# A change to a kernel

A Trainium2 kernel in Tile. Each change is traced through the code before it is run; then its result is given, and at the end why.

## The inputs

The reference program's inputs, by name, type and shape:

~~~text
x: float32 [32, 64, 128]
ctx_1024: float32 [32, 1601, 128]
mask_BxS2_bk0: bool [32, 1601]
L0_xattn_ln_x_g: float32 [128]
L0_xattn_ln_x_b: float32 [128]
L0_xattn_ln_l_g: float32 [128]
L0_xattn_ln_l_b: float32 [128]
L0_xattn_Wq: float32 [128, 1024]
L0_xattn_Wkv: float32 [128, 2048]
L0_xattn_Wout: float32 [1024, 128]
L0_xattn_ln_o_g: float32 [128]
L0_xattn_ln_o_b: float32 [128]
L0_attn_Wq: float32 [128, 128]
L0_attn_bq: float32 [128]
L0_attn_Wk: float32 [128, 128]
L0_attn_bk: float32 [128]
L0_attn_Wv: float32 [128, 128]
L0_attn_bv: float32 [128]
L0_attn_Wo: float32 [128, 128]
L0_attn_bo: float32 [128]
L0_attn_slopes: float32 [16]
L0_ffn_clip_x: float32 [1]
L0_ffn_clip_down: float32 [1]
L0_ffn_w_gate: float32 [352, 128]
L0_ffn_w_up: float32 [352, 128]
L0_ffn_w_down: float32 [128, 352]
~~~

## The kernel

This version passes the check below. Parts that the changes do not touch are left out, as marked.

~~~python
from contextlib import ExitStack
import concourse.bass as bass
import concourse.tile as tile
from concourse import bass_isa, mybir
from concourse.masks import make_identity
from concourse._compat import with_exitstack
FP = mybir.dt.float32
U8 = mybir.dt.uint8
I32 = mybir.dt.int32
AF = mybir.ActivationFunctionType
ALU = mybir.AluOpType
AX = mybir.AxisListType
PSUM = bass.MemoryType.PSUM
P = 128
D = 128
B = 32
SL = 64
NP = B // 2
S2 = 1601
SW = 448
H = 16
E = 64
HD = D // H
FI = 352
EPS = 1e-5
BIG = 1e30
MAGIC = 12582912.0
QMAX = 127.0
@with_exitstack
def perceiver_layer(
    ctx: ExitStack,
    tc: tile.TileContext,
    x, context, mask,
    ln_x_g, ln_x_b, ln_l_g, ln_l_b, wq, wkv, wout, ln_o_g, ln_o_b,
    swq, sbq, swk, sbk, swv, sbv, swo, sbo, slopes,
    clip_x, clip_down, w_gate, w_up, w_down,
    out,
):
    nc = tc.nc
    xf = x.rearrange("b i d -> (b i) d").rearrange("(t p) d -> p t d", p=P)
# ... lines 41 to 49 stand in the diff
        return ps_m.tile([P, 512], FP, tag="m", name="bank_m")
    def bank_s():
# ... lines 52 to 59 stand in the diff
    with tc.tile_pool(name="look", bufs=1) as look:
        mk = look.tile([B, S2], U8, name="mk")
        nc.sync.dma_start(out=mk, in_=mask)
        any_ = look.tile([B, 1], FP, name="any_")
        nc.vector.tensor_reduce(any_, mk[:, : S2 - SW], AX.X, ALU.max)
        bt = bank_t()
        nc.tensor.transpose(bt[:1, :B], any_, ident[:B, :B])
        nc.vector.tensor_reduce(early, bt[:1, :B], AX.X, ALU.max)
    wide = nc.values_load(
        early, min_val=0, max_val=1,
        skip_runtime_bounds_check_because="the maximum of a boolean tensor",
    )
    x1 = const.tile([P, NP, D], FP, name="x1")
    for t4 in range(0, NP, 4):
        nc.sync.dma_start(out=x1[:, t4 : t4 + 4, :], in_=xf[:, t4 : t4 + 4, :])
    def row(ap, n=D, name=None):
        r = const.tile([P, n], FP, name=name, tag=name)
        nc.gpsimd.dma_start(out=r, in_=ap.partition_broadcast(P))
        return r
    gl_r, bl_r = row(ln_l_g, name="gl_r"), row(ln_l_b, name="bl_r")
    gx_r, bx_r = row(ln_x_g, name="gx_r"), row(ln_x_b, name="bx_r")
    go_r, bo_r = row(ln_o_g, name="go_r"), row(ln_o_b, name="bo_r")
    sbv_r, sbo_r = row(sbv, name="sbv_r"), row(sbo, name="sbo_r")
    slo_r = row(slopes, H, name="slo_r")
    sbq_c = const.tile([P, 1], FP, name="sbq_c")
    nc.gpsimd.dma_start(out=sbq_c, in_=sbq.unsqueeze(1))
    sbk_c = const.tile([P, 1], FP, name="sbk_c")
    nc.gpsimd.dma_start(out=sbk_c, in_=sbk.unsqueeze(1))
    def per_tile(st, n):
        return st.unsqueeze(2).to_broadcast([P, n, D])
    def per_col(r, n):
        return r.unsqueeze(1).to_broadcast([P, n, D])
    def normalise(dst, src, n, sq, eng):
        mean = small.tile([P, n], FP, tag=f"mean{n}", name="mean")
        nc.vector.tensor_reduce(mean, src, AX.X, ALU.add)
        nc.vector.tensor_scalar_mul(mean, mean, 1.0 / D)
        eng.tensor_tensor(dst, src, per_tile(mean, n), ALU.subtract)
        nc.scalar.activation(sq, dst, AF.Square)
        rstd = small.tile([P, n], FP, tag=f"rstd{n}", name="rstd")
        nc.vector.tensor_reduce(rstd, sq, AX.X, ALU.add)
        nc.vector.tensor_scalar(rstd, rstd, 1.0 / D, EPS, ALU.mult, ALU.add)
        nc.gpsimd.tensor_tensor(rstd, rstd, mhalf[:, :n], ALU.pow)
        eng.tensor_tensor(dst, dst, per_tile(rstd, n), ALU.mult)
    def affine(dst, n, g, b, eng):
        eng.tensor_tensor(dst, dst, per_col(g, n), ALU.mult)
        eng.tensor_tensor(dst, dst, per_col(b, n), ALU.add)
    turn = [0]
    def evacuate(dst, src):
        turn[0] ^= 1
        if turn[0]:
# ... lines 110 to 122 stand in the diff
    lnT = const.tile([P, NP, P], FP, name="lnT")
    ln = const.tile([P, NP, D], FP, name="ln")
    with tc.tile_pool(name="prep", bufs=1) as prep:
        wq_sb = prep.tile([P, 8, P], FP, name="wq_sb")
        nc.sync.dma_start(out=wq_sb, in_=wq.rearrange("d (c f) -> d c f", f=P))
        wkv_sb = prep.tile([P, 16, P], FP, name="wkv_sb")
        nc.sync.dma_start(out=wkv_sb, in_=wkv.rearrange("d (c f) -> d c f", f=P))
        wout_sb = prep.tile([P, 8, D], FP, name="wout_sb")
        nc.sync.dma_start(out=wout_sb, in_=wout.rearrange("(c f) d -> f c d", f=P))
        sw_sb = prep.tile([P, 4, D], FP, name="sw_sb")
        for j, w in enumerate((swq, swk, swv, swo)):
            nc.sync.dma_start(out=sw_sb[:, j, :], in_=w)
        wqT = prep.tile([P, 8, D], FP, name="wqT")
        wkvT = prep.tile([P, 16, D], FP, name="wkvT")
        for c in range(0, 8, 4):
            transposed(wqT[:, c : c + 4, :], [wq_sb[:, c + j, :] for j in range(4)])
        for c in range(0, 16, 4):
            transposed(wkvT[:, c : c + 4, :], [wkv_sb[:, c + j, :] for j in range(4)])
        transposed(swT, [sw_sb[:, j, :] for j in range(4)])
        for dst, left, loff, right, scale in (
            (a_sb, wqT, 0, wkvT, E ** -0.5),
            (b_sb, wkvT, 8, wout_sb, 1.0),
        ):
            for g in range(2):
                for par in range(2):
                    pm = bank_m().rearrange("p (j c) -> p j c", c=D)
                    rows = slice(E * par, E * par + E)
                    for j in range(4):
                        nc.tensor.matmul(
                            pm[:, j, :],
                            lhsT=left[rows, loff + 4 * g + j, :],
                            rhs=right[rows, 4 * g + j, :],
                            start=True,
                            stop=True,
                        )
                    view = dst.rearrange("p (g j r) c -> p g r j c", g=2, r=2)[:, g, par]
                    nc.vector.tensor_scalar_mul(view, pm, scale)
        sq = prep.tile([P, NP, D], FP, name="sq_x")
        lat = prep.tile([P, NP, D], FP, name="lat")
        normalise(lat, x1, NP, sq, nc.vector)
        normalise(ln, lat, NP, sq, nc.vector)
        affine(ln, NP, gl_r, bl_r, nc.gpsimd)
        for t in range(0, NP, 4):
            transposed(lnT[:, t : t + 4, :], [ln[:, t + j, :] for j in range(4)])
    blk = const.tile([P, H], FP, name="blk")
    nc.gpsimd.memset(blk, 1.0)
    nc.gpsimd.affine_select(
        out=blk, in_=blk, compare_op=ALU.is_ge, fill=0.0, base=0,
        pattern=[[-HD, H]], channel_multiplier=1,
    )
    nc.gpsimd.affine_select(
# ... lines 174 to 193 stand in the diff
        )
    bias = const.tile([P, H, SL], FP, name="bias")
    nc.gpsimd.tensor_tensor(
        bias,
        dist.unsqueeze(1).to_broadcast([P, H, SL]),
        slo_r.unsqueeze(2).to_broadcast([P, H, SL]),
        ALU.mult,
    )
# ... lines 202 to 223 stand in the diff
                out=r[:, 1 : 1 + nt, :],
                in_=context[b, lo : lo + nt * P].rearrange("(p n) d -> p n d", n=nt),
# ... lines 226 to 235 stand in the diff
                ad[:, SL:P], m[:, :SL], BIG, -BIG, ALU.mult, ALU.add
            )
            nc.gpsimd.tensor_scalar(
                ad[:, P : P + nt * P].rearrange("q (n p) -> q n p", p=P),
                m[:, lo:hi].rearrange("q (p n) -> q n p", n=nt),
                BIG, -BIG, ALU.mult, ALU.add,
            )
            if rest:
# ... lines 244 to 283 stand in the diff
                ps = bank_s()
                nc.tensor.matmul(
                    ps[:, : e - k], lhsT=w, rhs=xTs[b][:, k:e], start=True, stop=True
                )
                nc.vector.tensor_tensor_reduce(
                    out=s[:, k:e], in0=ps[:, : e - k], in1=addend[b % 2][:, k:e],
                    scale=-1.0, scalar=3e38 if j == 0 else low[:, j - 1 : j],
                    op0=ALU.add, op1=ALU.min, accum_out=low[:, j : j + 1],
                )
            den = small.tile([P, 1], FP, tag="den", name="den")
            nc.scalar.activation(
                s, s, AF.Exp, bias=low[:, len(pieces) - 1 :], scale=-1.0, accum_out=den
            )
# ... lines 297 to 308 stand in the diff
                bt = bank_t().rearrange("p (j c) -> p j c", c=P)
                for j in range(n, e):
                    nc.tensor.transpose(bt[:, j - n, :], s[:, j * P : (j + 1) * P], ident)
                nc.scalar.copy(pT[:, n:e, cols], bt[:, : e - n, :])
            if rest:
# ... lines 314 to 474 stand in the diff
    with ExitStack() as fctx:
        ff = fctx.enter_context(tc.tile_pool(name="ff", bufs=1))
        fw = fctx.enter_context(tc.tile_pool(name="fw", bufs=2))
        widths = [min(P, FI - c * P) for c in range((FI + P - 1) // P)]
        NC = len(widths)
        def quantise(dst, src, tmp, rs, s):
            nc.vector.tensor_scalar(tmp, src, rs, QMAX, ALU.mult, ALU.min)
            nc.vector.tensor_scalar(tmp, tmp, -QMAX - 1.0, MAGIC, ALU.max, ALU.add)
            nc.vector.tensor_scalar(dst, tmp, MAGIC, s, ALU.subtract, ALU.mult)
        def weight(dst, src, w):
            s = small.tile([P, 1], FP, tag="ws", name="ws")
            nc.vector.tensor_reduce(s[:w], src, AX.X, ALU.max, apply_absolute_value=True)
            nc.vector.tensor_scalar_mul(s[:w], s[:w], 1.0 / QMAX)
            rs = small.tile([P, 1], FP, tag="wrs", name="wrs")
            nc.vector.reciprocal(rs[:w], s[:w])
            tmp = fw.tile([P, FI], FP, tag="wtmp", name="wtmp")
            quantise(dst, src, tmp[:w, : src.shape[1]], rs[:w], s[:w])
        guT = ff.tile([P, 2, FI], FP, name="guT")
        for k, w_ in enumerate((w_gate, w_up)):
            for c, w in enumerate(widths):
                nat = fw.tile([P, D], FP, tag="nat", name="nat")
                nc.sync.dma_start(out=nat[:w], in_=w_[c * P : c * P + w, :])
                qd = fw.tile([P, D], FP, tag="qd", name="qd")
                weight(qd[:w], nat[:w], w)
                transposed(guT[:, k, c * P : c * P + w].unsqueeze(1), [qd[:w]])
        dn = ff.tile([P, FI], FP, name="dn")
        nc.sync.dma_start(out=dn, in_=w_down)
        weight(dn, dn, P)
        dnT = ff.tile([P, NC, D], FP, name="dnT")
        for c, w in enumerate(widths):
            bt = bank_t()
            nc.tensor.transpose(bt[:w, :D], dn[:, c * P : c * P + w], ident)
            evacuate(dnT[:w, c, :], bt[:w, :D])
        def act_scale(clip, mx, name):
            cl = ff.tile([P, 1], FP, name=f"cl_{name}", tag=f"cl_{name}")
            nc.sync.dma_start(out=cl, in_=clip.partition_broadcast(P))
            nc.scalar.activation(cl, cl, AF.Sigmoid)
            s = ff.tile([P, 1], FP, name=f"s_{name}", tag=f"s_{name}")
            nc.gpsimd.partition_all_reduce(s, mx, P, bass_isa.ReduceOp.max)
            nc.vector.tensor_tensor(s, s, cl, ALU.mult)
            nc.vector.tensor_scalar_mul(s, s, 1.0 / QMAX)
            rs = ff.tile([P, 1], FP, name=f"rs_{name}", tag=f"rs_{name}")
            nc.vector.reciprocal(rs, s)
            return s, rs
        xl = ff.tile([P, NP, D], FP, name="xl3")
        sq = ff.tile([P, NP, D], FP, name="sq3")
        normalise(xl, x1, NP, sq, nc.vector)
        mx = ff.tile([P, 1], FP, name="mx")
        nc.vector.tensor_reduce(mx, xl, AX.XY, ALU.max, apply_absolute_value=True)
        s_x, rs_x = act_scale(clip_x, mx, "x")
        quantise(xl, xl, sq, rs_x, s_x)
        xqT = ff.tile([P, NP, P], FP, name="xqT")
        for t in range(0, NP, 4):
            transposed(xqT[:, t : t + 4, :], [xl[:, t + j, :] for j in range(4)])
        TB = 512
        NB = NP * P // TB
        hT = [
            ff.tile([P, NC, TB], FP, name=f"hT{i}", tag=f"hT{i}") for i in range(NB)
        ]
        mxs = ff.tile([P, NB * NC], FP, name="mxs")
        nc.gpsimd.memset(mxs, 0.0)
        for i in range(NB):
            rhs = xqT[:, 4 * i : 4 * i + 4, :].rearrange("p t c -> p (t c)")
            for c, w in enumerate(widths):
                ps = [bank_s(), bank_s()]
                for k in range(2):
                    nc.tensor.matmul(
                        ps[k][:w, :], lhsT=guT[:, k, c * P : c * P + w], rhs=rhs,
                        start=True, stop=True,
                    )
                h = hT[i][:w, c, :]
                sg = fw.tile([P, TB], FP, tag="sg", name="sg")
                nc.scalar.activation(sg[:w], ps[0][:w, :], AF.Sigmoid)
                nc.vector.tensor_tensor(sg[:w], sg[:w], ps[0][:w, :], ALU.mult)
                nc.vector.tensor_tensor(h, sg[:w], ps[1][:w, :], ALU.mult)
                nc.vector.tensor_reduce(
                    mxs[:w, i * NC + c : i * NC + c + 1], h, AX.X, ALU.max,
                    apply_absolute_value=True,
                )
        mxh = ff.tile([P, 1], FP, name="mxh")
        nc.vector.tensor_reduce(mxh, mxs, AX.X, ALU.max)
        s_h, rs_h = act_scale(clip_down, mxh, "h")
        for i in range(NB):
# ... lines 558 to 561 left out
            for j in range(4):
                pm = bank_m()
                for c, w in enumerate(widths):
                    nc.tensor.matmul(
                        pm[:, :D], lhsT=hT[i][:w, c, j * P : (j + 1) * P], rhs=dnT[:w, c, :],
                        start=(c == 0), stop=(c == NC - 1),
                    )
                nc.vector.tensor_tensor(y[:, j, :], x1[:, 4 * i + j, :], pm[:, :D], ALU.add)
# ... lines 570 to 578 left out
_OUTS = [((B, SL, D), "float32")]
def kernel(**inputs):
# ... lines 581 to 586 left out
    arrays, args = {}, []
    for name in _INS:
        a = _np.ascontiguousarray(inputs[name])
        arrays[f"in_{name}_dram"] = a
        args.append(nc.dram_tensor(f"in_{name}_dram", a.shape, _mybir.dt.from_np(a.dtype), kind="ExternalInput").ap())
    for i, (shape, dtype) in enumerate(_OUTS):
        dt = _mybir.dt.from_np(_np.dtype(dtype))
        args.append(nc.dram_tensor(f"out_{i}_dram", shape, dt, kind="ExternalOutput").ap())
    with _tile.TileContext(nc) as tc:
        perceiver_layer(tc, *args)
    r = _run(nc, [arrays], core_ids=[0])
    got = tuple(r.results[0][f"out_{i}_dram"] for i in range(len(_OUTS)))
    return got[0]
~~~

## The check

Each version is built for the chip and then run in the instruction-level simulator with its race detector on. The run must end, and the outputs must be finite and agree with the reference within bounds. A version can fail by a data race, a semaphore race, a deadlock, NaN or inf, wrong values, a read of memory that it has not written, or a refusal by the build. The simulator fills memory that was never written with NaN and refuses most reads of bytes that still belong to an earlier tile. Tile gives a tile its slot at its first write; tiles of one tag take their slots in the order in which the code first writes them, while other ready work may be reordered; a deadlock over slots is found when the kernel is built.

## Change 1, to the kernel above

~~~diff
--- before.py
+++ after.py
@@ -41,9 +41,9 @@
     of = out.rearrange("b i d -> (b i) d").rearrange("(t p) d -> p t d", p=P)
     const = ctx.enter_context(tc.tile_pool(name="const", bufs=1))
     small = ctx.enter_context(tc.tile_pool(name="small", bufs=4))
-    ps_s = ctx.enter_context(tc.tile_pool(name="ps_s", bufs=4, space=PSUM))
+    ps_s = ctx.enter_context(tc.tile_pool(name="ps_s", bufs=3, space=PSUM))
     ps_t = ctx.enter_context(tc.tile_pool(name="ps_t", bufs=2, space=PSUM))
-    ps_m = ctx.enter_context(tc.tile_pool(name="ps_m", bufs=2, space=PSUM))
+    ps_m = ctx.enter_context(tc.tile_pool(name="ps_m", bufs=3, space=PSUM))
     def bank_t():
         return ps_t.tile([P, 512], FP, tag="t", name="bank_t")
     def bank_m():
@@ -52,8 +52,6 @@
         return ps_s.tile([P, 512], FP, tag="s", name="bank_s")
     ident = const.tile([P, P], FP, name="ident")
     make_identity(nc, ident)
-    ones = const.tile([P, P], FP, name="ones")
-    nc.gpsimd.memset(ones, 1.0)
     mhalf = const.tile([P, NP], FP, name="mhalf")
     nc.gpsimd.memset(mhalf, -0.5)
     early = const.tile([1, 1], I32, name="early")
@@ -110,13 +108,13 @@
             nc.scalar.copy(dst, src)
         else:
             nc.vector.tensor_copy(dst, src)
-    def transposed(dst, srcs):
+    def transposed(dst, srcs, copy=None):
         n = len(srcs)
         w = srcs[0].shape[0]
         bt = bank_t().rearrange("p (j c) -> p j c", c=P)
         for j, s in enumerate(srcs):
             nc.tensor.transpose(bt[:, j, :w], s, ident[:w, :w])
-        evacuate(dst, bt[:, :n, :w])
+        (copy or evacuate)(dst, bt[:, :n, :w])
     a_sb = const.tile([P, H, D], FP, name="a_sb")
     b_sb = const.tile([P, H, D], FP, name="b_sb")
     swT = const.tile([P, 4, D], FP, name="swT")
@@ -174,20 +172,11 @@
         out=blk, in_=blk, compare_op=ALU.is_ge, fill=0.0, base=HD - 1,
         pattern=[[HD, H]], channel_multiplier=-1,
     )
-    vblk = const.tile([P, H // 2, D], FP, name="vblk")
-    nc.gpsimd.memset(vblk, 1.0)
+    blk8 = const.tile([P, H // 2], FP, name="blk8")
+    nc.gpsimd.tensor_tensor(blk8, blk[:, : H // 2], blk[:, H // 2 :], ALU.add)
     dist = const.tile([P, SL], FP, name="dist")
     for r in range(2):
         half = slice(r * SL, (r + 1) * SL)
-        nc.gpsimd.affine_select(
-            out=vblk[half], in_=vblk[half], compare_op=ALU.is_ge, fill=0.0, base=-HD * r,
-            pattern=[[-2 * HD, H // 2], [1, D]], channel_multiplier=0,
-        )
-        nc.gpsimd.affine_select(
-            out=vblk[half], in_=vblk[half], compare_op=ALU.is_ge, fill=0.0,
-            base=HD * r + HD - 1,
-            pattern=[[2 * HD, H // 2], [-1, D]], channel_multiplier=0,
-        )
         nc.gpsimd.iota(
             dist[half], pattern=[[1, SL]], base=0, channel_multiplier=-1,
             allow_small_or_imprecise_dtypes=True,
@@ -202,22 +191,30 @@
     def attention(actx, name, sc):
         keep = actx.enter_context(tc.tile_pool(name=f"keep{name}", bufs=1))
         two = actx.enter_context(tc.tile_pool(name=f"two{name}", bufs=2))
-        one = actx.enter_context(tc.tile_pool(name=f"one{name}", bufs=1))
         first = S2 - sc
         nt, rest = divmod(sc - SL, P)
         n_all = 1 + nt + (rest > 0)
         sk = SL + sc
         rows = [P] * (1 + nt) + [rest] * (rest > 0)
-        xns = [keep.tile([P, n_all, D], FP, name=f"xn{i}", tag=f"xn{i}") for i in range(2)]
+        narrow = sk <= 512
+        NX = 3 if narrow else 2
+        xns = [keep.tile([P, n_all, D], FP, name=f"xn{i}", tag=f"xn{i}") for i in range(NX)]
         addend = [keep.tile([P, sk], FP, name=f"addend{i}", tag=f"addend{i}") for i in range(2)]
+        vxs = [
+            keep.tile([P, H // 2, 2, 2, HD + 1], FP, name=f"vx{i}", tag=f"vx{i}") for i in range(2)
+        ]
+        for x_ in xns:
+            nc.gpsimd.memset(x_[:SL, 0, :], 0.0)
+            if rest:
+                nc.gpsimd.memset(x_[:, 1 + nt, :], 0.0)
         for i in range(2):
-            nc.gpsimd.memset(xns[i][:SL, 0, :], 0.0)
-            if rest:
-                nc.gpsimd.memset(xns[i][:, 1 + nt, :], 0.0)
             nc.gpsimd.memset(addend[i][:, :SL], 0.0)
-        masks, xTs, qTs, oTs = {}, {}, {}, {}
+            nc.gpsimd.memset(vxs[i], 0.0)
+            for r in range(2):
+                nc.gpsimd.memset(vxs[i][r * SL : (r + 1) * SL, :, :, r, HD:], 1.0)
+        masks, xTs, qTs, oTs, probs, pTs = {}, {}, {}, {}, {}, {}
         def load(b):
-            r = xns[b % 2]
+            r = xns[b % NX]
             nc.sync.dma_start(out=r[SL:, 0, :], in_=context[b, first : first + SL])
             lo = first + SL
             nc.sync.dma_start(
@@ -226,10 +223,30 @@
             )
             if rest:
                 nc.sync.dma_start(out=r[:rest, 1 + nt, :], in_=context[b, S2 - rest :])
-            m = one.tile([P, sc], U8, tag="mask", name=f"mask{b}")
+            m = two.tile([P, sc], U8, tag="mask", name=f"mask{b}")
             nc.sync.dma_start(out=m, in_=mask[b, first:].partition_broadcast(P))
             masks[b] = m
+        def rstd_of(mv, n):
+            rstd = small.tile([P, n], FP, tag=f"rstd{n}{name}", name="rstd")
+            nc.vector.tensor_scalar_add(rstd, mv[:, :, 1], EPS)
+            nc.gpsimd.tensor_tensor(rstd, rstd, mhalf[:, :n], ALU.pow)
+            return rstd
         def prepare(b):
+            xn = xns[b % NX]
+            st = small.tile([P, n_all, 6], FP, tag=f"st{name}", name="st")
+            mv = small.tile([P, n_all, 2], FP, tag=f"mv{name}", name="mv")
+            for n in range(n_all):
+                nc.vector.bn_stats(out=st[:, n, :], in_=xn[:, n, :])
+                nc.vector.bn_aggr(out=mv[:, n, :], in_=st[:, n, :])
+            rstd = rstd_of(mv, n_all)
+            for n in range(n_all):
+                nc.vector.tensor_scalar(
+                    xn[:, n, :], xn[:, n, :], mv[:, n, 0:1], rstd[:, n : n + 1],
+                    ALU.subtract, ALU.mult,
+                )
+            affine(xn, n_all, gx_r, bx_r, nc.gpsimd)
+            t, u = divmod(b, 2)
+            nc.sync.dma_start(out=xn[:SL, 0, :], in_=ln[u * SL : (u + 1) * SL, t, :])
             m, ad = masks.pop(b), addend[b % 2]
             lo, hi = SL, SL + nt * P
             nc.gpsimd.tensor_scalar(
@@ -244,40 +261,33 @@
                 nc.gpsimd.tensor_scalar(
                     ad[:, P + nt * P :], m[:, hi:], BIG, -BIG, ALU.mult, ALU.add
                 )
-            xn = xns[b % 2]
-            sq = two.tile([P, n_all, D], FP, tag="sqx", name=f"sq{b}", bufs=1)
-            normalise(xn, xn, n_all, sq, nc.gpsimd)
-            affine(xn, n_all, gx_r, bx_r, nc.gpsimd)
-            t, u = divmod(b, 2)
-            nc.sync.dma_start(out=xn[:SL, 0, :], in_=ln[u * SL : (u + 1) * SL, t, :])
         def keys_T(b):
-            xn = xns[b % 2]
+            xn = xns[b % NX]
             xT = two.tile([P, sk], FP, tag="xT", name=f"xT{b}")
             view = xT[:, : (1 + nt) * P].rearrange("p (n c) -> p n c", c=P)
             for n in range(0, 1 + nt, 4):
                 e = min(n + 4, 1 + nt)
-                transposed(view[:, n:e, :], [xn[:, j, :] for j in range(n, e)])
+                transposed(view[:, n:e, :], [xn[:, j, :] for j in range(n, e)], nc.scalar.copy)
             if rest:
                 transposed(xT[:, (1 + nt) * P :].unsqueeze(1), [xn[:rest, 1 + nt, :]])
             xTs[b] = xT
-        def queries(t):
-            qT = two.tile([P, 2, H, SL], FP, tag="qT", name=f"qT{t}")
-            for h4 in range(0, H, 4):
-                pm = bank_m()
-                for j in range(4):
-                    nc.tensor.matmul(
-                        pm[:, j * P : (j + 1) * P], lhsT=a_sb[:, h4 + j, :], rhs=lnT[:, t, :],
-                        start=True, stop=True,
-                    )
-                evacuate(
-                    qT[:, :, h4 : h4 + 4, :].rearrange("p u h i -> p h u i"),
-                    pm.rearrange("p (h u i) -> p h u i", h=4, u=2),
-                )
-            qTs[t] = qT
+        def queries(t, h4):
+            if h4 == 0:
+                qTs[t] = two.tile([P, 2, H, SL], FP, tag="qT", name=f"qT{t}")
+            pm = bank_m()
+            for j in range(4):
+                nc.tensor.matmul(
+                    pm[:, j * P : (j + 1) * P], lhsT=a_sb[:, h4 + j, :], rhs=lnT[:, t, :],
+                    start=True, stop=True,
+                )
+            evacuate(
+                qTs[t][:, :, h4 : h4 + 4, :].rearrange("p u h i -> p h u i"),
+                pm.rearrange("p (h u i) -> p h u i", h=4, u=2),
+            )
         def logits(b, c):
             t, u = divmod(b, 2)
             w = qTs[t][:, u, 2 * c : 2 * c + 2, :].rearrange("p h i -> p (h i)")
-            s = two.tile([P, sk], FP, tag="s", name=f"s{b}_{c}", bufs=3 if sk <= 512 else 2)
+            s = two.tile([P, sk], FP, tag="s", name=f"s{b}_{c}", bufs=4 if narrow else 2)
             pieces = [(k, min(k + 512, sk)) for k in range(0, sk, 512)]
             low = small.tile([P, len(pieces)], FP, tag=f"low{name}", name="low")
             for j, (k, e) in enumerate(pieces):
@@ -297,12 +307,12 @@
             rden = small.tile([P, 1], FP, tag="rden", name="rden")
             nc.vector.reciprocal(rden, den)
             nc.vector.tensor_scalar_mul(s, s, rden)
-            return (s,)
-        group = {}
-        def attend(b, c, s):
+            probs[b, c] = s
+        def turned(b, c):
+            s = probs.pop((b, c))
             if c % 2 == 0:
-                group["pT"] = two.tile([P, n_all, 2 * P], FP, tag="pT", name=f"pT{b}_{c}")
-            pT = group["pT"]
+                pTs[b, c] = two.tile([P, n_all, 2 * P], FP, tag="pT", name=f"pT{b}_{c}")
+            pT = pTs[b, c - c % 2]
             cols = slice((c % 2) * P, (c % 2 + 1) * P)
             for n in range(0, 1 + nt, 4):
                 e = min(n + 4, 1 + nt)
@@ -314,161 +324,205 @@
                 bt = bank_t()
                 nc.tensor.transpose(bt[:rest, :P], s[:, (1 + nt) * P :], ident)
                 evacuate(pT[:rest, 1 + nt, cols], bt[:rest, :P])
-            if c % 2 == 0:
-                return
+        def attend(b, c):
             t, u = divmod(b, 2)
-            if c == 1 and u == 0:
-                oTs[t] = one.tile([P, H, 2, SL], FP, tag="oT", name=f"oT{t}", bufs=2 if sk <= 512 else 1)
+            if c == 0 and u == 0:
+                oTs[t] = two.tile(
+                    [P, H, 2, SL], FP, tag="oT", name=f"oT{t}", bufs=2 if narrow else 1
+                )
+            pT = pTs.pop((b, c))
             po = bank_m()
-            xn = xns[b % 2]
+            xn = xns[b % NX]
             for n, k in enumerate(rows):
                 nc.tensor.matmul(
                     po[:, : 2 * P], lhsT=xn[:k, n, :], rhs=pT[:k, n, :],
                     start=(n == 0), stop=(n == n_all - 1),
                 )
-            h0 = 2 * (c - 1)
             nc.vector.tensor_copy(
-                oTs[t][:, h0 : h0 + 4, u, :], po[:, : 2 * P].rearrange("p (h i) -> p h i", i=SL)
+                oTs[t][:, 2 * c : 2 * c + 4, u, :],
+                po[:, : 2 * P].rearrange("p (h i) -> p h i", i=SL),
             )
         def norm1(dst, src):
-            sq1 = two.tile([P, 1, D], FP, tag="sq1", name="sq1")
-            normalise(dst, src, 1, sq1, nc.vector)
-        def project(t):
-            oT = oTs.pop(t)
-            pm = bank_m()
-            for h in range(H):
+            st = small.tile([P, 1, 6], FP, tag="st1", name="st1")
+            nc.vector.bn_stats(out=st[:, 0, :], in_=src)
+            mv = small.tile([P, 1, 2], FP, tag="mv1", name="mv1")
+            nc.vector.bn_aggr(out=mv[:, 0, :], in_=st[:, 0, :])
+            rstd = rstd_of(mv, 1)
+            nc.vector.tensor_scalar(dst, src, mv[:, 0, 0:1], rstd, ALU.subtract, ALU.mult)
+        own = {}
+        def project(t, half):
+            if half == 0:
+                own[t] = bank_m()
+            pm, oT = own[t], oTs[t]
+            for h in range(8 * half, 8 * half + 8):
                 nc.tensor.matmul(
                     pm[:, :D], lhsT=oT[:, h].rearrange("p u i -> p (u i)"), rhs=b_sb[:, h, :],
                     start=(h == 0), stop=(h == H - 1),
                 )
-            o = two.tile([P, 1, D], FP, tag="o", name=f"o{t}")
-            nc.vector.tensor_copy(o[:, 0, :], pm[:, :D])
-            norm1(o, o)
-            affine(o, 1, go_r, bo_r, nc.vector)
-            nc.vector.tensor_tensor(x1[:, t, :], x1[:, t, :], o[:, 0, :], ALU.add)
-        own = {}
+            if half == 0:
+                return
+            oTs.pop(t)
+            o = two.tile([P, D], FP, tag="o", name=f"o{t}")
+            norm1(o, pm[:, :D])
+            nc.vector.tensor_tensor(o, o, go_r, ALU.mult)
+            nc.vector.tensor_tensor(o, o, bo_r, ALU.add)
+            nc.vector.tensor_tensor(x1[:, t, :], x1[:, t, :], o, ALU.add)
+            xl = two.tile([P, D], FP, tag="xl", name=f"xl{t}")
+            norm1(xl, x1[:, t, :])
+            own[t] = xl
+        def self_T(t):
+            xlT = two.tile([P, P], FP, tag="xlT", name=f"xlT{t}")
+            transposed(xlT.unsqueeze(1), [own[t]], nc.scalar.copy)
+            own[t] = xlT
         def self_qkv(t):
-            xl = two.tile([P, 1, D], FP, tag="xl", name=f"xl{t}")
-            norm1(xl, x1[:, t : t + 1, :])
-            xlT = two.tile([P, P], FP, tag="xlT", name=f"xlT{t}")
-            transposed(xlT.unsqueeze(1), [xl[:, 0, :]])
+            xlT = own[t]
             pm = bank_m()
             nc.tensor.matmul(pm[:, :P], lhsT=swT[:, 0, :], rhs=xlT, start=True, stop=True)
             nc.tensor.matmul(pm[:, P : 2 * P], lhsT=swT[:, 1, :], rhs=xlT, start=True, stop=True)
+            pv = pm[:, 2 * P :]
+            for u in range(2):
+                nc.tensor.matmul(
+                    pv[:, u * D : (u + 1) * D],
+                    lhsT=xlT[:, u * SL : (u + 1) * SL].unsqueeze(1).to_broadcast([P, 2, SL]),
+                    rhs=swT[:, 2, :], start=True, stop=True,
+                )
             qk = two.tile([P, 2, P], FP, tag="qk", name=f"qk{t}")
+            nc.scalar.activation(qk[:, 1, :], pm[:, P : 2 * P], AF.Identity, bias=sbk_c)
             nc.vector.tensor_scalar(
                 qk[:, 0, :], pm[:, :P], sbq_c, HD ** -0.5, ALU.add, ALU.mult
             )
-            nc.vector.tensor_scalar_add(qk[:, 1, :], pm[:, P : 2 * P], sbk_c)
-            pv = bank_m()
+            kx = []
             for u in range(2):
-                for r in range(2):
+                k_ = two.tile([P, H // 2, SL], FP, tag="kx", name=f"kx{t}_{u}")
+                nc.gpsimd.tensor_tensor(
+                    k_,
+                    qk[:, 1, u * SL : (u + 1) * SL].unsqueeze(1).to_broadcast([P, H // 2, SL]),
+                    blk8.unsqueeze(2).to_broadcast([P, H // 2, SL]),
+                    ALU.mult,
+                )
+                kx.append(k_)
+            for r in range(2):
+                half = slice(r * SL, (r + 1) * SL)
+                nc.vector.tensor_tensor(
+                    vxs[t % 2][half, :, :, r, :HD],
+                    pv[half].rearrange("p (u j r d) -> p r j u d", u=2, r=2, d=HD)[:, r],
+                    sbv_r[half].rearrange("p (j r d) -> p r j d", r=2, d=HD)[:, r]
+                    .unsqueeze(2).to_broadcast([SL, H // 2, 2, HD]),
+                    ALU.add,
+                )
+            own[t] = qk, kx
+        def self_softmax(t):
+            qk, kx = own[t]
+            ps = [bank_s(), bank_s()]
+            for g in range(2):
+                half = slice(g * SL, (g + 1) * SL)
+                for u in range(2):
                     nc.tensor.matmul(
-                        pv[r * SL : (r + 1) * SL, u * D : (u + 1) * D],
-                        lhsT=xlT[:, u * SL : (u + 1) * SL], rhs=swT[:, 2, :],
+                        ps[g][u * SL : (u + 1) * SL, :],
+                        lhsT=qk[half, 0, u * SL : (u + 1) * SL],
+                        rhs=kx[u][half].rearrange("p h k -> p (h k)"),
                         start=True, stop=True,
                     )
-            v = two.tile([P, 2, D], FP, tag="v", name=f"v{t}")
-            nc.vector.tensor_tensor(
-                v, pv[:, : 2 * D].rearrange("p (u d) -> p u d", d=D), per_col(sbv_r, 2), ALU.add
-            )
-            kx, vx = [], []
-            for u in range(2):
-                k_ = two.tile([P, H, SL], FP, tag="kx", name=f"kx{t}_{u}")
-                nc.gpsimd.tensor_tensor(
-                    k_,
-                    qk[:, 1, u * SL : (u + 1) * SL].unsqueeze(1).to_broadcast([P, H, SL]),
-                    blk.unsqueeze(2).to_broadcast([P, H, SL]),
-                    ALU.mult,
-                )
-                kx.append(k_)
-                v_ = two.tile([P, H // 2, D], FP, tag="vx", name=f"vx{t}_{u}")
-                nc.gpsimd.tensor_tensor(v_, vblk, per_col(v[:, u, :], H // 2), ALU.mult)
-                vx.append(v_)
-            own[t] = qk, kx, vx
-        def self_softmax(t):
-            qk, kx, vx = own.pop(t)
-            ps = [bank_s(), bank_s()]
-            for u in range(2):
-                kf = kx[u].rearrange("p h k -> p (h k)")
-                for half in range(2):
-                    nc.tensor.matmul(
-                        ps[half][u * SL : (u + 1) * SL, :],
-                        lhsT=qk[:, 0, u * SL : (u + 1) * SL],
-                        rhs=kf[:, half * 512 : (half + 1) * 512],
-                        start=True, stop=True,
-                    )
-            p = one.tile([P, H, SL], FP, tag="p", name=f"p{t}")
-            for half in range(2):
-                hs = slice(half * 8, half * 8 + 8)
+            p = two.tile([P, H, SL], FP, tag="p", name=f"p{t}", bufs=1)
+            for g in range(2):
+                hs = slice(g * 8, g * 8 + 8)
                 nc.vector.tensor_tensor(
-                    p[:, hs], ps[half].rearrange("p (h k) -> p h k", k=SL), bias[:, hs], ALU.add
+                    p[:, hs], ps[g].rearrange("p (h k) -> p h k", k=SL), bias[:, hs], ALU.add
                 )
             stat = small.tile([P, H], FP, tag="stat", name="stat")
             nc.vector.tensor_reduce(stat, p, AX.X, ALU.max)
-            wide = stat.unsqueeze(2).to_broadcast([P, H, SL])
-            nc.vector.tensor_tensor(p, p, wide, ALU.subtract)
+            nc.gpsimd.tensor_tensor(
+                p, p, stat.unsqueeze(2).to_broadcast([P, H, SL]), ALU.subtract
+            )
             nc.scalar.activation(p, p, AF.Exp)
-            tot = small.tile([P, H], FP, tag="tot", name="tot")
-            nc.vector.tensor_reduce(tot, p, AX.X, ALU.add)
-            nc.vector.reciprocal(tot, tot)
-            nc.gpsimd.tensor_tensor(
-                p, p, tot.unsqueeze(2).to_broadcast([P, H, SL]), ALU.mult
-            )
-            own[t] = p, vx
-        def self_out(t):
-            p, vx = own.pop(t)
-            pf = p.rearrange("p h k -> p (h k)")
-            pT = one.tile([P, H // 2, P], FP, tag="spT", name=f"spT{t}")
+            own[t] = p
+        def self_pT(t):
+            pf = own[t].rearrange("p h k -> p (h k)")
+            pT = two.tile([P, H // 2, P], FP, tag="spT", name=f"spT{t}", bufs=1)
             for j in range(0, H // 2, 4):
                 transposed(
                     pT[:, j : j + 4, :],
                     [pf[:, (j + i) * P : (j + i + 1) * P] for i in range(4)],
                 )
+            own[t] = pT
+        def self_values(t):
+            pT = own[t]
+            W = 4 * (HD + 1)
             pc = bank_m()
+            for j in range(H // 2):
+                nc.tensor.matmul(
+                    pc[:, j * W : (j + 1) * W],
+                    lhsT=pT[:, j, :], rhs=vxs[t % 2][:, j].rearrange("p u r d -> p (u r d)"),
+                    start=True, stop=True,
+                )
+            cx = two.tile([P, D], FP, tag="cx", name=f"cx{t}")
+            rs = small.tile([P, H // 2, 2], FP, tag="rs", name="rs")
             for u in range(2):
-                for j in range(H // 2):
-                    nc.tensor.matmul(
-                        pc[:, u * SL : (u + 1) * SL],
-                        lhsT=vx[u][:, j, :], rhs=pT[:, j, u * SL : (u + 1) * SL],
-                        start=(j == 0), stop=(j == H // 2 - 1),
-                    )
+                half = slice(u * SL, (u + 1) * SL)
+                mine = pc[half, : H // 2 * W].rearrange(
+                    "p (j u r d) -> p u j r d", u=2, r=2, d=HD + 1
+                )[:, u]
+                nc.vector.reciprocal(rs[half], mine[:, :, :, HD])
+                nc.vector.tensor_tensor(
+                    cx[half].rearrange("p (j r d) -> p j r d", r=2, d=HD),
+                    mine[:, :, :, :HD],
+                    rs[half].unsqueeze(3).to_broadcast([SL, H // 2, 2, HD]),
+                    ALU.mult,
+                )
+            own[t] = cx
+        def self_cT(t):
             cT = two.tile([P, P], FP, tag="cT", name=f"cT{t}")
-            evacuate(cT, pc[:, :P])
+            transposed(cT.unsqueeze(1), [own[t]], nc.scalar.copy)
+            own[t] = cT
+        def self_out(t):
             po = bank_m()
-            nc.tensor.matmul(po[:, :D], lhsT=cT, rhs=swT[:, 3, :], start=True, stop=True)
+            nc.tensor.matmul(po[:, :D], lhsT=own.pop(t), rhs=swT[:, 3, :], start=True, stop=True)
             o = two.tile([P, D], FP, tag="so", name=f"so{t}")
             nc.vector.tensor_tensor(o, po[:, :D], sbo_r, ALU.add)
             nc.vector.tensor_tensor(x1[:, t, :], x1[:, t, :], o, ALU.add)
+        steps = [(b, c) for b in range(B) for c in range(H // 2)]
+        CH = H
+        later = {}
+        def at(step, f, *args):
+            later.setdefault(step, []).append((f, args))
+        for t in range(NP):
+            e = CH * (t + 1)
+            at(e + 4, project, t, 0)
+            at(e + 5, project, t, 1)
+            at(e + 9, self_T, t)
+            at(e + 10, self_qkv, t)
+            at(e + 12, self_softmax, t)
+            at(e + 16, self_pT, t)
+            at(e + 17, self_values, t)
+            at(e + 18, self_cT, t)
+            at(e + 19, self_out, t)
+            if t + 1 < NP:
+                for i in range(4):
+                    at(e - 6 + i, queries, t + 1, 4 * i)
+        for b in range(B):
+            s0 = b * H // 2
+            if b + 1 < B:
+                at(s0, prepare, b + 1)
+                at(s0 + 6, keys_T, b + 1)
+            if b + 2 < B:
+                at(s0 + (4 if narrow else 5), load, b + 2)
         load(0)
+        load(1)
         prepare(0)
-        queries(0)
+        for i in range(4):
+            queries(0, 4 * i)
         keys_T(0)
-        waiting, last = [], None
-        for b in range(B):
-            for c in range(H // 2):
-                now = (b, c, *logits(b, c))
-                if last is not None:
-                    attend(*last)
-                    if last[1] == H // 2 - 1 and last[0] % 2 == 1:
-                        t = last[0] // 2
-                        waiting += [(f, t) for f in (project, self_qkv, self_softmax, self_out)]
-                last = now
-                if b + 1 < B:
-                    if c == 1:
-                        load(b + 1)
-                    if c == 3:
-                        prepare(b + 1)
-                    if c == 5 and b % 2 == 1:
-                        queries((b + 1) // 2)
-                    if c == 6:
-                        keys_T(b + 1)
-                if c in (1, 2, 3, 4) and waiting:
-                    f, t = waiting.pop(0)
-                    f(t)
-        attend(*last)
-        for f in (project, self_qkv, self_softmax, self_out):
-            f(NP - 1)
+        last = max(later)
+        for i in range(last + 1):
+            if i < len(steps):
+                logits(*steps[i])
+            if 2 <= i < len(steps) + 2:
+                turned(*steps[i - 2])
+            if 3 <= i < len(steps) + 3 and steps[i - 3][1] % 2 == 1:
+                b, c = steps[i - 3]
+                attend(b, c - 1)
+            for f, args in later.get(i, ()):
+                f(*args)
     for arm in tc.Switch(wide, 2):
         with ExitStack() as actx:
             attention(actx, "nw"[arm], (SW, S2)[arm])
~~~

### Trace

1. Hunks in order.
- Pools: `ps_s` 4 to 3 banks, `ps_m` 2 to 3, `ps_t` stays 2.
- `ones` and `vblk` go; `blk8` [128, 8] arrives.
- `transposed` takes an optional `copy`.
- `attention`: pool `one` goes; `NX` context buffers (3 narrow, 2 wide); `vxs` [128, 8, 2, 2, 9] twice; mask tag gets two slots.
- `prepare`: statistics by `bn_stats`/`bn_aggr`.
- `queries` in four calls; `logits` stores into `probs`; old `attend` splits into `turned` and `attend`.
- `project` in two halves; the self-attention in seven functions with row sums taken by matmul.
- A step table `at(step, f, ...)` replaces the `waiting` list.

2. PSUM space: 3 + 2 + 3 = 8 tiles of [128, 512] fp32, 2 KiB each per partition. That is exactly the eight banks the Trainium skill's PSUM page gives. Closed.

3. Removed names. Apart from the removed `affine_select` calls that shaped it in place, `vblk` was read only by the removed `v_` multiply. `ones` has no reader in the printed lines; lines 558 to 561 and 570 to 578 are left out and cannot be judged.

4. `blk8`. `blk[p, h]` is 1 where p // 8 == h. The sum of its two halves is 1 where p // 8 is j or j + 8. On partitions 0 to 63 column j selects head j; on 64 to 127 it selects head 8 + j. `self_softmax` uses `qk[half, 0, ...]` against `kx[u][half]` with K = 64, so `ps[g]` holds heads 8g to 8g + 7, 8 × 64 = 512 columns. `hs = slice(g * 8, g * 8 + 8)` agrees. Could two row tiles meet in one bank? Row tile g writes only `ps[g]`, so they are in separate banks. Closed.

5. `self_qkv`. Columns 0:128 are q, 128:256 k, and `pv = pm[:, 2 * P :]` has 256 columns. The stationary operand `to_broadcast([P, 2, SL])` is 128 columns with a zero step in its outer free dimension; partitions still come from dim 0. The output repeats the 64 value rows in both partition halves. Whether the builder takes this two-dimensional stationary pattern is not shown; the Trainium skill states no rule on zero steps there. The regions in `pm` are disjoint, each one matmul with `start=True`; that clears bits, not data, and nothing accumulates, so all four survive.

6. `vxs`. Source `pv[half]` as "p r j u d" at r is [64, 8, 2, 8]; the destination `[half, :, :, r, :HD]` is [64, 8, 2, 8]; the bias broadcasts to [SL, 8, 2, 8]. Who writes column 8? The memset of 1.0 at `[..., r, HD:]`, after the zero memset; later writes stop at `:HD`. All operands of one instruction start on the same partition, 0 or 64.

7. `self_values`. `pT[:, j]` has rows r·64 + k for head 2j + r. Against `vxs[:, j]` each column group (u', r, d) receives only the half r, since the other half is zero, and column 8 sums the probabilities. W = 36, 8 × 36 = 288 columns, inside one bank. `mine` selects u' = u for row half u, so the reciprocal normalises each head by its own sum. The old division by `tot` is replaced correctly. Patterns have three free dimensions, which `s3s3d3_tt` carries.

8. Normalisation. `bn_aggr` gives mean in column 0 and variance in column 1; `rstd_of` adds EPS and raises to -0.5 with `mhalf[:, :n]`, n at most 14 of 16. `norm1` reads PSUM as the single tensor input. Rows `[:SL, 0]` are zeroed by memset before the first statistics, so no unwritten bytes are read.

9. Step table. Pair t occupies steps 16t to 16t + 15, e = 16(t + 1). The last `attend` of the pair is at step e - 1 + 3 = e + 2; `project(t, 0)` is at e + 4. `queries(t + 1, ...)` run at e - 6 to e - 3, before logits at e. `keys_T(b + 1)` at 8b + 6 precedes 8b + 8. The last pair ends at e + 19 = 275 with `last = max(later)`, so the tail is executed.

10. Slots, narrow (sk = 512, rest = 0, n_all = 4). `s` has four slots: live are steps i, i - 1, i - 2. `pT` has two: the pair two back was attended two steps before. `oT` has two. `own[t] = bank_m()` stays open from e + 4 to e + 5; the only `attend` near is at e + 4 and the next at e + 6, so three banks suffice.

11. Slots, wide, which is built too. `s` has two: s of step i is first written before `turned(i - 2)` is coded. Does this cycle? `turned(i - 2)` needs s(i - 2), a `ps_t` bank and a `pT` slot, none waiting on s(i), so it can be moved ahead. `oT` has one: `attend` at e + 4 writes the new `oT` before `project(t, ...)` reads the old. `project` needs a second `ps_m` bank after the one `attend` holds; three exist. No cycle. `self_softmax` takes two of three `ps_s` banks after the logits before it; they release in order.

12. Context buffers, narrow. `load(b + 2)` at 8b + 4 writes `xns[(b + 2) % 3]`, held by b - 1; its last `attend` is at 8(b - 1) + 10 = 8b + 2. `prepare(b + 2)` follows at 8b + 8. For b = 0 it fills buffer 2, fresh. For b = 29, load(31) writes buffer 1, held by batch 28, finished at 234 against step 236. Correct.

13. Context buffers, wide. `load(b + 2)` is at 8b + 5 with `xns[b % 2]`, the buffer of b itself. `attend(b, 0)` is at 8b + 4, but `attend(b, 2)`, `(b, 4)`, `(b, 6)` come at 8b + 6, 8b + 8, 8b + 10. They are coded after the load, so Tile orders them after it and they read batch b + 2's raw rows as values. Nothing restores batch b. The wide arm thus gives finite wrong values, with no race.

14. When does arm 1 run? Only when `early`, the maximum of `mk[:, : S2 - SW]`, is 1. The check's mask is not printed. The narrow arm of 448 keys pays only when the early 1153 mask entries are all zero, which suggests that the checked input takes arm 0; that is an inference.

15. Masks and addends. Mask b + 2 loads at 8b + 4 after `prepare(b + 1)` at 8b, so two slots hold. `addend[(b + 1) % 2]` is rewritten at 8b after the logits of b - 1 ended at 8b - 1. Closed.

16. Weighing. Step 13 is a definite fault of the wide arm and would give wrong values if any checked mask reaches back beyond the last 448 entries. The narrow arm traces clean; its riskiest new access is the rotated context buffer, closed by `r = xns[b % NX]` with NX = 3 and the load at s0 + 4. The build shows no cycle. The forecast is a narrow lean towards passing on a narrow input, with wrong values as the likeliest failure.

Verdict before the run: it passes the check (chance of passing: 54 in 100).

### Result

The version was refused by the build.

~~~text
AssertionError: matmul: the stationary operand (lhsT) lowers to [[128, 128], [0, 2], [1, 64]], which must be a [K, M] pattern with exactly one free dimension (got 3 dims including the partition dim); slice or rearrange lhsT so its free dims merge (the compiler back end: "RHS AP can only have one free dimension")
  line 650, in kernel: perceiver_layer(tc, *args)
  line 528, in perceiver_layer: attention(actx, "nw"[arm], (SW, S2)[arm])
  line 525, in attention: f(*args)
  line 384, in self_qkv: nc.tensor.matmul(
~~~

## Trying a fix

The builder wants `lhsT` to be [K, M] with one free dimension. The `lhsT` in `self_qkv` is `xlT[:, u * SL : (u + 1) * SL]` with `unsqueeze(1).to_broadcast([P, 2, SL])`: 128 partitions of step 128, then [0, 2] and [1, 64]. A step of 0 cannot merge with 64 columns of step 1. Step 5 left this open. Each row half of `pv` needs the 64 value rows, so two matmuls per `u`, each with the plain 64-column slice, supply them with no added tile. The other printed stationary operands are plain slices or merge. Separately, step 13 found that the wide `load(b + 2)` at s0 + 5 overwrites batch b. The last `attend` of b is at s0 + 10, so the load belongs there, and `prepare(b + 2)` at 8b + 11.

~~~diff
--- before.py
+++ after.py
@@ -382,9 +382,10 @@
             pv = pm[:, 2 * P :]
             for u in range(2):
-                nc.tensor.matmul(
-                    pv[:, u * D : (u + 1) * D],
-                    lhsT=xlT[:, u * SL : (u + 1) * SL].unsqueeze(1).to_broadcast([P, 2, SL]),
-                    rhs=swT[:, 2, :], start=True, stop=True,
-                )
+                for r in range(2):
+                    nc.tensor.matmul(
+                        pv[r * SL : (r + 1) * SL, u * D : (u + 1) * D],
+                        lhsT=xlT[:, u * SL : (u + 1) * SL],
+                        rhs=swT[:, 2, :], start=True, stop=True,
+                    )
             qk = two.tile([P, 2, P], FP, tag="qk", name=f"qk{t}")
             nc.scalar.activation(qk[:, 1, :], pm[:, P : 2 * P], AF.Identity, bias=sbk_c)
@@ -503,8 +504,8 @@
             s0 = b * H // 2
             if b + 1 < B:
-                at(s0, prepare, b + 1)
+                at(s0 + (0 if narrow else 3), prepare, b + 1)
                 at(s0 + 6, keys_T, b + 1)
             if b + 2 < B:
-                at(s0 + (4 if narrow else 5), load, b + 2)
+                at(s0 + (4 if narrow else 10), load, b + 2)
         load(0)
         load(1)
~~~

Each new `lhsT` has one free dimension of 64 columns, and the four value matmuls fill disjoint regions of `pm` with nothing accumulating. The kernel before the change wrote the same halves. In the wide arm the load follows the last `attend` of its buffer, and `prepare(b + 1)` at s0 + 3 still precedes `keys_T` at s0 + 6. No tile is added. The remaining risk is a later build refusal, or a slot or space fault in either arm, that this message hid. Chance of passing: 77 in 100.

The patched version passed the check.

The pass confirms that the plain 64-column `lhsT` cures the refusal for the check; the version was not run on a chip. It does not prove the two schedule changes, since no run tested them alone and no result is tied to the wide arm. The patch keeps the other parts of the change but gives up the one matmul per `u` over a broadcast, using two, and in the wide arm codes the load five steps later and `prepare` three.

## Why change 1 failed

The rule comes from the build's message: a stationary operand needs exactly one free dimension. Two free dimensions of more than one element each merge only if the outer step equals the inner extent times the inner step. Before the change, `self_qkv` gave the value matmuls plain slices and filled each row half of `pv` by its own call. In either arm, a load may be coded only after the last reader of its buffer's old batch.

On a chip. The build refuses this version, so no program exists and nothing reaches a chip.

The trace in hindsight. Step 5 reached the line but left it open: "Whether the builder takes this two-dimensional stationary pattern is not shown". The doubt was never carried into step 16, which called the context buffer the riskiest new access and the narrow arm clean. The latter was false, since `self_qkv` is built in either arm. The printed code hinted at the rule: `lhsT=oT[:, h].rearrange("p u i -> p (u i)")` flattens a stationary operand.

Step 13's fault was real by the code, though the build refusal hid whether the check would meet it. One detail was wrong: in the failing version the attend at 8b + 10 is coded after `prepare(b + 2)` at 8b + 8, so it reads normalised rows of batch b + 2, not raw ones. The patched version codes that load after the attend at 8b + 10, but its pass does not show which arm the input took.

To carry over. When a change gives a matmul a broadcast `lhsT`, write out its [step, count] pairs: unless the free dimensions merge into one, this builder refuses it. A legality question left open on a new operand belongs in the forecast.
